# A change to a kernel

A Trainium2 kernel in raw Bass. Each change is traced through the code before it is run; then its result is given, and at the end why.

## The inputs

From the reference program:

~~~python
kernel_name = 'mk_sandwich_d1_jaxref_r8_2fe901'
~~~

The reference program's inputs, by name, type and shape:

~~~text
L0_attn_x: float32 [1, 2048, 128]
L0_attn_Wq: float32 [128, 128]
L0_attn_Wk: float32 [128, 128]
L0_attn_Wv: float32 [128, 128]
L0_attn_gq: float32 [8]
L0_attn_gk: float32 [8]
L0_attn_Wo: float32 [128, 128]
L0_attn_bo: float32 [128]
L0_attn_ln_w: float32 [128]
L0_attn_ln_b: float32 [128]
L0_ffn_ln_gamma: float32 [128]
L0_ffn_ln_beta: float32 [128]
L0_ffn_router_w: float32 [128, 8]
L0_ffn_gate_up_w: float32 [8, 128, 1024]
L0_ffn_down_w: float32 [8, 512, 128]
L0_ffn_shared_gate_up_w: float32 [128, 256]
L0_ffn_shared_down_w: float32 [128, 128]
~~~

## The kernel

This version passes the check below. Parts that the changes do not touch are left out, as marked.

~~~python
from contextlib import ExitStack
import concourse.bass as bass
from concourse import mybir
P = 128
T = 2048
D = 128
H = 16
HD = D // H
SLOTS = 4
G = 4
NG = H // G
TB = 512
SUB = TB // P
NB = T // TB
ST = T // P
E = 8
F = 512
FC = F // P
NQKV = 3 * D + H
NT = 15
NU = NT + 1
WE = 2 * F + FC * D
GS, DS = 3, 5
ROUNDS = NG * ST
LAG = 3
THRESH, SHARP, EPS, NORM_EPS = 0.29514, 15.0, 1e-5, 1e-12
QK_SCALE = 64.0
RSQRT_MAGIC = 1597463007.0
F32 = mybir.dt.float32
F32R = mybir.dt.float32r
F16 = mybir.dt.float16
BF16 = mybir.dt.bfloat16
I32 = mybir.dt.int32
# ... lines 34 to 42 left out
NCONST, NVEC = C_TILE + NT, 5 + HD + 3 * D
K_IDENT, K_UNDER, K_ONES = 0, P, 2 * P
# ... lines 45 to 54 stand in the diff
PROLOGUE = [("tokens", 0), ("project", 0), ("square", 0), ("tokens", 1), ("project", 1), ("high", 0),
            ("square", 1), ("turn", 0), ("tokens", 2), ("rounds", 1), ("high", 1), ("project", 2),
# ... lines 57 to 63 left out
PARTS = [(u, part) for u in range(1, NU) for part in (0, 1, 2)] + [(u, 1) for u in range(NU, NU + LAG)]
CARRIED_PARTS = PARTS[LAST_PART + 1 - FIRST_PART:]
def parts_in(i, k):
    parts = [(i - 1, *CARRIED_PARTS[n])
             for n, at in enumerate(CARRIED) if at == k and i > 1]
    parts += [(i, 0, part) for part, at in SHARED_PARTS.items() if at == k]
    if FIRST_PART <= k <= LAST_PART:
        parts.append((i, *PARTS[k - FIRST_PART]))
    return parts if i > 0 else []
def build(nc, x, wqkv, vecs, consts, ident16, wo, router, gu, down, out):
    ctx = ExitStack()
    with ctx:
        def sb(name, shape, dt=F32):
            return ctx.enter_context(nc.sbuf_tensor(name, shape, dt))
        def sem(name):
            return ctx.enter_context(nc.semaphore(name))
# ... lines 80 to 86 left out
        vg = sb("vg", [P, ST, H, HD])
# ... lines 88 to 101 left out
        gu_ring = sb("gu_ring", [P, GS, 4 * F], F16)
        dn_ring = sb("dn_ring", [P, DS, 2 * FC * D], F16)
# ... lines 104 to 124 left out
        pause = sb("pause", [P, 1])
# ... lines 126 to 134 left out
        place = sb("place", [P, SUB, E])
# ... lines 136 to 149 left out
        y_out = work[:, 14 * TB:14 * TB + NT * D].rearrange("p (n d) -> p n d", d=D)
        xg = work[:, 18 * TB:18 * TB + NT * D].bitcast(F16).rearrange("p (n d) -> p n d", d=2 * D)
        def gu_in(e):
            return work[:, e * WE:e * WE + (2 * F if e < E else 2 * P)]
        def down_in(e):
            return work[:, e * WE + 2 * F:(e + 1) * WE] if e < E else work[:, e * WE + 2 * P:e * WE + 3 * P]
# ... lines 156 to 161 stand in the diff
                return pro_ctx.enter_context(nc.sbuf_tensor(name, shape, dt))
            x_sb = scratch("x_sb", [P, ST, D])
# ... lines 164 to 181 left out
        gu_dram = nc.dram_tensor("gu_dram", (E, P, 4 * F), F16).ap()
        dn_dram = nc.dram_tensor("dn_dram", (E, P, 2 * FC * D), F16).ap()
# ... lines 184 to 187 left out
        AV = ctx.enter_context(nc.psum_tensor("AV", [P, TB], F32))
        GB = ctx.enter_context(nc.psum_tensor("GB", [P, TB], F32))
        UO = ctx.enter_context(nc.psum_tensor("UO", [P, 2, TB], F32))
        UB, OB = UO[:, 0, :], UO[:, 1, :]
# ... lines 192 to 210 left out
        weights_saved = [sem(f"weights_saved{n}") for n in range(GS)]
        mask_ready = sem("mask_ready")
        rank_mm = sem("rank_mm")
        slot_ready = sem("slot_ready")
# ... lines 215 to 217 left out
        tiles_in = [sem(f"tiles_in{n}") for n in range(3)]
        tile_mm = sem("tile_mm")
# ... lines 220 to 225 stand in the diff
        setup = sem("setup")
        pro = sem("pro")
# ... lines 228 to 245 left out
        av_mm = sem("av_mm")
        gateb_mm = sem("gateb_mm")
# ... lines 248 to 253 stand in the diff
        router_mm = sem("router_mm")
        diff_ready = sem("diff_ready")
        twt_ready = sem("twt_ready")
        gate_mm = sem("gate_mm")
        up_mm = sem("up_mm")
        gate_clipped = sem("gate_clipped")
        prod_ready = sem("prod_ready")
        sg_ready = sem("sg_ready")
        hid_ready = sem("hid_ready")
        hid_high = sem("hid_high")
        hid_split = sem("hid_split")
        down_mm = sem("down_mm")
        out_ready = sem("out_ready")
        out_saved = sem("out_saved")
        def late(i):
            return i == NB
        def gate_bank(i, u):
            return S[:, 0, :] if late(i) and u % 2 else GB[:]
        def up_bank(i, u):
            return (S[:, 1, :] if u % 2 else UB) if late(i) else GB[:]
# ... lines 274 to 282 stand in the diff
            return min(u + 2, NT)
        def tile_group(t):
# ... lines 285 to 287 left out
        def score_banks(i, k, half):
            pair = score_pair(2 * (i * ROUNDS + k) + half)
            return UO[:] if pair == 2 else S[:, 2 * pair:2 * pair + 2, :]
# ... lines 291 to 306 stand in the diff
            def count(self, ins):
                self.n += 1
# ... lines 309 to 316 left out
        def wait(eng, s, value):
            if not isinstance(value, int) or value > 0:
                eng.wait_ge(s, value)
        block = ctx.enter_context(nc.Block())
        @block.sync
        def _(sp):
# ... lines 323 to 327 left out
            for e in range(E + 1):
                sp.dma_start(gu_in(e), gu[:, e * 2 * F:e * 2 * F + (2 * F if e < E else 2 * P)]).then_inc(in_weights[e // 3], 16)
                sp.dma_start(down_in(e), down[:, e * FC * D:(e + 1) * FC * D if e < E else e * FC * D + D]).then_inc(in_weights[e // 3], 16)
            sp.wait_ge(cleared, 1)
            sp.dma_start(xs_dram.rearrange("(n p) d -> p n d", p=P),
                         gu_ring[:].rearrange("p n d -> p (n d)")[:, 0:NT * 2 * D].rearrange("p (n d) -> p n d", d=2 * D)).then_inc(xs_cleared, 16)
# ... lines 334 to 336 left out
            def stage(i, g):
                sp.wait_ge(gateb_mm, i * NG + g + 1)
                sp.wait_ge(score_mm, 2 * (i * ROUNDS + (g + 1) * ST))
                sp.dma_start(qT[:, g, :], q_dram[i + 1, :, g, :]).then_inc(q_staged[g], 16)
            def residual(i):
                wait(sp, out_ready, i - 2)
                sp.dma_start(x1[i % 2], x[:, (i - 1) * SUB:i * SUB, :]).then_inc(in_x1, 16)
            def save_weights(e):
                sp.wait_ge(weights_split, e + 1)
# ... lines 346 to 361 stand in the diff
                    sp.wait_ge(scattered, i * 2 * SUB * 16)
                    wait(sp, tile_mm, (i - 1) * NT)
                sp.dma_start(xg[:, t0:t1, :], xs_dram[t0 * P:t1 * P, :].rearrange("(n p) d -> p n d", p=P)).then_inc(tiles_in[n], 16)
            def save_y(i, t):
                if t == 0:
                    wait(sp, y_gathered[i % 2], (i - 1) // 2 * 2 * SUB * 16)
                sp.wait_ge(y_ready, (i - 1) * NU + t + 2)
                sp.dma_start(ys_dram[i % 2][t * P:(t + 1) * P, :], y_out[:, t, :]).then_inc(y_saved, 16)
            def save_result(i):
                sp.wait_ge(out_ready, i)
                sp.dma_start(out[:, (i - 1) * SUB:i * SUB, :], result).then_inc(out_saved, 16)
# ... lines 373 to 378 stand in the diff
                        save_y(i - 1, NT - 5 + t)
                if i > 1:
                    save_y(i - 1, NT - 2)
                load_tiles(i, 0)
                if i > 1:
                    save_y(i - 1, NT - 1)
                load_tiles(i, 1)
                load_tiles(i, 2)
                for t in range(3, NT):
# ... lines 388 to 411 left out
            for n in range(GS):
                sp.wait_ge(weights_saved[n], len(range(n, E, GS)) * 32)
            for i in range(1, NB + 1):
# ... lines 415 to 422 stand in the diff
            for g in range(NG):
                sp.wait_ge(q_staged[g], (NB - 1) * 16)
        @block.gpsimd
        def _(pool):
            nc.gpsimd.memset(gu_ring[:].rearrange("p n d -> p (n d)")[:, 0:NT * 2 * D], 0.0).then_inc(cleared, 1)
            for b in range(NB):
                for done, src, dst in ((hi_ready, (0, 0), HIGH_AGAIN), (lo_ready, LOW_SLOT, LOW_AGAIN)):
                    for w in (0, 1):
                        pool.wait_ge(done, b * 2 + w + 1)
                        nc.gpsimd.tensor_scalar(split[:, w, :, dst[w], :], split[:, w, :, src[w], :], 1.0, 0.0,
                                                ALU.mult, ALU.add).then_inc(repeated, 1)
            def scatter(i, pairs):
                if pairs[0] == 0:
                    pool.wait_ge(slot_ready, i)
                    pool.wait_ge(row_ready, i * 2)
                    if i == 1:
                        pool.wait_ge(xs_cleared, 16)
                    for n in range(3):
                        wait(pool, tiles_in[n], (i - 1) * 16)
                for n in pairs:
                    nc.gpsimd.indirect_dma_start(
                        xs_dram, bass.IndirectOffsetOnAxis(ap=slot[:, i % 2, n:n + 1], axis=0),
                        xrow[:, n % SUB, :], None).then_inc(scattered, 16)
            def gather(i, pairs):
                if pairs[0] == 0:
                    pool.wait_ge(y_saved, i * NT * 16)
                    if i == 1:
                        pool.wait_ge(q_saved, NB * 16)
                    if not late(i):
                        wait(pool, out_ready, i - 1)
                for n in pairs:
                    nc.gpsimd.indirect_dma_start(
                        (y_last if late(i) else y_tok)[:, n // SUB, n % SUB, :], None, ys_dram[i % 2],
                        bass.IndirectOffsetOnAxis(ap=slot[:, i % 2, n:n + 1], axis=0)).then_inc(y_gathered[i % 2], 16)
            def product(i, u):
                n = (i - 1) * NU + u
                pool.wait_ge(prod_ready, n + 1)
# ... lines 460 to 463 left out
            for i in range(1, NB + 1):
                if i == 1:
                    scatter(i, range(8))
                elif late(i):
                    scatter(i, range(8))
                    product(i - 1, NU - 2)
                    product(i - 1, NU - 1)
# ... lines 471 to 479 stand in the diff
                        gather(i - 1, (u - 1,))
                    elif 1 < i < NB and 1 <= u <= SUB:
# ... lines 482 to 484 left out
        def _(act):
# ... lines 486 to 489 left out
            def transposed(b):
                act.wait_ge(hT_mm, b + 1)
                wait(act, qkv_mm, b * SUB)
                nc.scalar.activation(hT, UB, ACT.Copy).then_inc(hT_ready, 1)
            def project(b):
                if b >= 2:
                    act.wait_ge(lo_ready, 2 * b - 2)
                for j in range(SUB):
                    act.wait_ge(qkv_mm, b * SUB + j + 1)
                    nc.scalar.activation(raw[b % 2][:, j, :], (GB, OB)[j % 2][:, 0:NQKV], ACT.Copy).then_inc(raw_ready, 1)
# ... lines 500 to 519 left out
            def tile_copied(i, t):
                act.wait_ge(tile_mm, (i - 1) * NT + t + 1)
                act.wait_ge(up_mm, (i - 1) * NU + t - 1 if t >= 3 else (i - 2) * NU + t + NT - 1)
                nc.scalar.activation(xT[:, t % 3, :], tile_bank(i, t), ACT.Copy).then_inc(tile_turned, 1)
            def hidden_high(i, c):
                n = (i - 1) * NU + c
                act.wait_ge(hid_ready, n + 1)
                if n >= LAG:
                    act.wait_ge(down_mm, n - LAG + 1)
                nc.scalar.activation(hid_hi[:, n % LAG], hid[c % 2], ACT.Copy).then_inc(hid_high, 1)
# ... lines 530 to 533 left out
            def sigmoids(i, k):
                for half in (0, 1):
                    act.wait_ge(score_mm, i * 2 * ROUNDS + 2 * k + half + 1)
# ... lines 537 to 563 left out
            for u, part in CARRIED_PARTS:
                if part == 0:
                    silu(NB - 1, u)
            for u in range(NU + 1):
                if u < NU:
                    silu(NB, u)
                for t in turned_with(u):
                    tile_copied(NB, t)
                if u > 0:
                    hidden_high(NB, u - 1)
        @block.tensor
        def _(pe):
            pe.wait_ge(in_qkv, 16)
            pe.wait_ge(in_const, 3 * 16)
            def turn_hidden(b, turned):
                pe.wait_ge(h_ready, b * SUB + SUB)
                wait(pe, qk_copied, 4 * turned)
                wait(pe, hT_ready, b)
# ... lines 582 to 584 left out
            def project_qkv(b, turned):
# ... lines 586 to 588 left out
                wait(pe, qk_copied, 4 * turned)
                for j in range(SUB):
                    wait(pe, raw_ready, max(b * SUB + j - 1, 0))
                    bank, h, n = (GB, OB)[j % 2], hT[:, j * P:(j + 1) * P], 2 * D + H
                    nc.tensor.matmul(bank[:, 0:n], lnb_all[:], w_qkv[:, 0:n], start=True, stop=False)
                    nc.tensor.matmul(bank[:, 0:n], h, w_scaled[:], start=False, stop=True)
                    nc.tensor.matmul(bank[:, n:NQKV], h, w_qkv[:, n:NQKV], start=True, stop=True).then_inc(qkv_mm, 1)
            def turn_qk(b, projected, tokens):
# ... lines 597 to 599 left out
                for n in range(4):
# ... lines 601 to 604 left out
                    bank = (UB, OB)[n % 2][:].bitcast(F16)
                    for gg in (0, 1):
                        for j in range(SUB):
                            first = j * H + (2 * (n % 2) + gg) * G
# ... lines 609 to 612 left out
            def scores(i, k):
# ... lines 614 to 618 left out
                for j in range(G):
                    if j % 2 == 0:
                        wait(pe, sig_done, scores_before(2 * (i * ROUNDS + k) + j // 2))
# ... lines 622 to 628 left out
            def values(i, k):
                g, s = k // ST, k % ST
                if s == 0:
                    wait(pe, coll_ready, i * NG + g)
                if i == 0:
                    pe.wait_ge(vg_ready, s // SUB + 1)
                for j in range(G):
                    if j % 2 == 0:
                        pe.wait_ge(sig_done, i * 2 * ROUNDS + 2 * k + j // 2 + 1)
                    mm = nc.tensor.matmul(AV[32 * j:32 * j + HD, :], vg[:, s, G * g + j, :], res[:, k % 2, j, :],
                                          start=s == 0, stop=s == ST - 1)
                mm.then_inc(av_mm, 1)
            def gate_rows(i, g, readers):
# ... lines 642 to 645 left out
                nc.tensor.matmul(GB[:], gm_b[:], qT[:, g, :], start=False, stop=True).then_inc(gateb_mm, 1)
# ... lines 647 to 671 left out
            def free(readers):
                for s, value in readers:
                    wait(pe, s, value)
# ... lines 675 to 684 left out
            def turn_tile(i, t):
                pe.wait_ge(tiles_in[tile_group(t)], i * 16)
                if t >= 2 and late(i):
                    pe.wait_ge(tile_turned, (i - 1) * NT + t - 1)
                for w in (0, 1):
                    mm = nc.tensor.transpose(tile_bank(i, t)[:, w * P:(w + 1) * P], xg[:, t, w * P:(w + 1) * P], id16[:, K_IDENT:K_IDENT + P])
                mm.then_inc(tile_mm, 1)
            def three_passes(bank, w_hi, w_lo, v_hi, v_lo, first=True, last=True):
# ... lines 693 to 703 stand in the diff
                    mm = three_passes(bank[:, f], g[:, 0, w, f], g[:, 1, w, f], v[:, 0:P], v[:, P:2 * P])
                return mm
            def gate(i, u, readers):
                n, m = (i - 1) * NU + u, (i - 1) * NT + u - 1
                free(readers)
                if u == 0:
                    pe.wait_ge(xn_ready, i * 3)
# ... lines 711 to 723 stand in the diff
                free(readers)
                pe.wait_ge(hid_split, n + 1)
                for j in range(SUB):
                    t = slice(j * P, (j + 1) * P)
                    mm = three_passes(shared_bank(i)[:, j * D:(j + 1) * D], hid_hi[:, n % LAG, t], hid_lo[:, n % LAG, t],
                                      dn_shared[:, 0:D], dn_shared[:, D:2 * D])
                mm.then_inc(down_mm, 1)
                return [(y_ready, n + 1)]
            def hidden_out(i, u, readers):
# ... lines 733 to 740 stand in the diff
                                      c == 0, c == FC - 1)
                mm.then_inc(down_mm, 1)
                return [(y_ready, n + 1)]
            def turn_tiles(i, u, readers):
                free(readers)
                for t in turned_with(u):
                    turn_tile(i, t)
                return [(tile_turned, (i - 1) * NT + turned_until(u))]
            def unit_part(i, u, part, readers):
                if part == 0:
                    return gate(i, u, readers)
                if part == 2:
                    return up(i, u, readers)
                read = []
                if u > LAG:
                    read += hidden_out(i, u - LAG, readers)
                if turned_with(u):
                    read += turn_tiles(i, u, [] if u > LAG else readers)
                return read
            def rounds(i, experts, first=0):
                readers = [(gateb_copied, i * NG)] if experts else [(qk_copied, 4 * NB)]
                for k in range(first, ROUNDS):
                    parts = parts_in(i, k)
                    scores(i, k)
# ... lines 765 to 778 stand in the diff
                        project_first(i, k - PROJECT_ROUND, readers)
                    if k > 0:
                        values(i, k - 1)
                    elif i > 0:
                        values(i - 1, ROUNDS - 1)
                    if (i, LAG, 1) in parts:
                        readers = shared_out(i, readers)
                    for j, u, part in parts[1:]:
                        readers = unit_part(j, u, part, readers)
                    if k in GATE_ROUNDS:
                        g = GATE_ROUNDS.index(k)
                        gate_rows(i, g, readers)
                        readers = [(gateb_copied, i * NG + g + 1)]
            def late_out(i, u):
                n = (i - 1) * NU + u
# ... lines 794 to 800 stand in the diff
                    turn_hidden(b, turned)
                    tokens += 1
                elif what == "project":
                    project_qkv(b, turned)
                    projected += 1
                elif what == "turn":
                    turn_qk(b, projected, tokens)
                    turned += 1
                elif what == "rounds":
# ... lines 810 to 814 left out
            rounds(0, False, done)
            for i in range(1, NB):
# ... lines 817 to 838 stand in the diff
        def _(dve):
            v = nc.vector
            v.memset(sig_bias[:], -SHARP * THRESH).then_inc(setup, 1)
            v.memset(AV[:], 0.0).then_inc(setup, 1)
            v.memset(pause[:], 0.0).then_inc(out_saved, 16)
            s_var, s_t, s_fac = (small[:, n, :] for n in range(3))
            def stats(link, src, first=0, count=SUB):
# ... lines 846 to 863 left out
            def norms(j0, j1):
# ... lines 865 to 868 left out
                if j0 == 0:
                    dve.wait_ge(in_const, 3 * 16)
                    v.tensor_copy(lnb_all[:], col(V_LNB).to_broadcast([P, P])).then_inc(setup, 1)
                link(v.tensor_tensor(fac2[:, j0:j1], fac12[:, 1, j0:j1], var12[:, 1, j0:j1], ALU.mult))
                link(v.tensor_tensor(fac2[:, j0:j1], fac2[:, j0:j1], fac12[:, 0, j0:j1], ALU.mult))
            def tokens(b):
                wait(dve, hT_mm, b)
# ... lines 876 to 884 left out
            def gate_weights():
# ... lines 886 to 893 left out
                v.scalar_tensor_tensor(out=gm_a[:], in0=const_sb[:, C_MB:C_MB + P], scalar=gq_parts[:, 3:4], in1=gm_t[:],
                                       op0=ALU.mult, op1=ALU.add).then_inc(setup, 1)
                v.tensor_scalar(gm_b[:], const_sb[:, C_MA:C_MA + P], gq_parts[:, 4:5], None, ALU.mult).then_inc(setup, 1)
            def unit(b):
# ... lines 898 to 906 left out
                v.tensor_tensor(heads[b % 2], heads[b % 2], rn_t[:].rearrange("p (s n) -> p s n", s=SUB).unsqueeze(3)
                                .to_broadcast([P, SUB, 2 * H, HD]), ALU.mult).then_inc(unit_ready, 1)
# ... lines 909 to 936 left out
            def collapse(i, g):
                dve.wait_ge(av_mm, i * ROUNDS + (g + 1) * ST)
                dve.wait_ge(gateb_copied, i * NG + g + 1)
                if g == 0:
                    wait(dve, proj_mm, i)
                v.tensor_tensor(coll[:, g, :], AV[:], gate_q[:], ALU.mult).then_inc(coll_ready, 1)
            def attention_out(i, link):
                dve.wait_ge(proj_mm, i)
                sums = []
                for j in range(SUB + 1):
                    if j < SUB:
                        link.count(v.tensor_tensor(tok[:, j, :], GB[:, j * D:(j + 1) * D], vec_sb[:, V_BO:V_BO + D], ALU.add))
                        sums.append(link.n)
                    if j > 0:
# ... lines 951 to 957 stand in the diff
                for j in range(SUB):
                    ins = v.tensor_scalar(tok[:, j, :], tok[:, j, :], mv[:, j, 0:1], s_fac[:, j:j + 1], ALU.subtract, ALU.mult)
# ... lines 960 to 962 left out
                        link(ins)
# ... lines 964 to 969 stand in the diff
                    ins = v.tensor_scalar(tok[:, j, :], x1[i % 2][:, j, :], mv[:, j, 0:1], s_fac[:, j:j + 1], ALU.subtract, ALU.mult)
# ... lines 971 to 974 left out
            def expert_in(i):
                dve.wait_ge(n2_mm, i)
                v.tensor_scalar(xnT, GB[:], scale(S_GAM), scale(S_BET), ALU.mult, ALU.add).then_inc(xn_ready, 1)
            def shared_in(i):
                dve.wait_ge(xn_ready, i * 3 - 2)
                v.tensor_copy(xn_hi[:], xnT).then_inc(xn_ready, 1)
                dve.wait_ge(xn_ready, i * 3 - 1)
                v.tensor_tensor(xn_lo[:], xnT, xn_hi[:], ALU.subtract).then_inc(xn_ready, 1)
# ... lines 983 to 986 left out
            def rows_split(i):
                wait(dve, scattered, (i - 1) * 2 * SUB * 16)
# ... lines 989 to 991 left out
            def choose(i, link):
# ... lines 993 to 1008 left out
                for n in (0, 1):
                    link(v.tensor_tensor(hot[:, n], iota.unsqueeze(1).to_broadcast([P, SUB, E]),
                                         topf[:, :, n:n + 1].to_broadcast([P, SUB, E]), ALU.is_equal))
                v.tensor_tensor(mask[:], hot[:, 0], hot[:, 1], ALU.add).then_inc(mask_ready, 1)
            def places(i, link):
# ... lines 1014 to 1016 left out
                link(v.tensor_tensor(full[:], GB[:, SUB * E:(SUB + 1) * E].unsqueeze(2).to_broadcast([P, E, SUB]),
                                     k4.unsqueeze(1).to_broadcast([P, E, SUB]), ALU.is_gt))
                link(v.tensor_reduce(tiles[:], full[:], AX_X, ALU.add))
# ... lines 1020 to 1027 stand in the diff
                link(v.tensor_tensor(over[:], const_sb[:, C_TILE:C_TILE + NT].unsqueeze(2).to_broadcast([P, NT, E]),
                                     ends[:].unsqueeze(1).to_broadcast([P, NT, E]), ALU.is_ge))
                link(v.tensor_reduce(tilef[:], over[:], AX_X, ALU.add))
                v.tensor_scalar(tile_e[:, i % 2, :], tilef[:], float(E - 1), None, ALU.min).then_inc(tile_ready, 1)
            def hidden(i, u, part):
                n = (i - 1) * NU + u
                if part == 0:
                    dve.wait_ge(gate_mm, n + 1)
                    if n >= 2:
                        dve.wait_ge(sg_ready, n - 1)
                    v.tensor_scalar(gate_c[u % 2], gate_bank(i, u), scale(S_HI), scale(S_LO), ALU.min, ALU.max).then_inc(gate_clipped, 1)
                else:
                    dve.wait_ge(up_mm, n + 1)
                    dve.wait_ge(gate_clipped, n + 1)
                    if n >= 2:
                        dve.wait_ge(hid_ready, n - 1)
                    v.scalar_tensor_tensor(out=prod[u % 2], in0=gate_c[u % 2], scalar=scale(S_PROD), in1=up_bank(i, u),
                                           op0=ALU.mult, op1=ALU.mult).then_inc(prod_ready, 1)
            def hidden_low(i, u):
                n = (i - 1) * NU + u
                if not late(i):
                    dve.wait_ge(hid_ready, n + 1)
                    if n >= LAG:
                        dve.wait_ge(down_mm, n - LAG + 1)
                    v.tensor_copy(hid_hi[:, n % LAG], hid[u % 2]).then_inc(hid_high, 1)
                dve.wait_ge(hid_high, n + 1)
                v.tensor_tensor(hid_lo[:, n % LAG], hid[u % 2], hid_hi[:, n % LAG], ALU.subtract).then_inc(hid_split, 1)
            def tile_copied(i, t):
                dve.wait_ge(tile_mm, (i - 1) * NT + max(t + 1, 2))
                if t >= 3 or i > 1:
                    dve.wait_ge(up_mm, (i - 1) * NU + t - 1 if t >= 3 else (i - 2) * NU + t + NT - 1)
                v.tensor_copy(xT[:, t % 3, :], tile_bank(i, t)).then_inc(tile_turned, 1)
            def outputs(i, u):
                dve.wait_ge(down_mm, (i - 1) * NU + u + 1)
                if u == 0:
                    v.tensor_scalar(acc[i % 2], shared_bank(i).rearrange("p (s d) -> p s d", s=SUB), scale(S_OUT), None, ALU.mult).then_inc(y_ready, 1)
                    return
                if u == 1:
                    wait(dve, y_saved, (i - 1) * NT * 16)
                v.tensor_scalar(y_out[:, u - 1, :], y_bank(i, u), scale(S_OUT), None, ALU.mult).then_inc(y_ready, 1)
            def drain(i, n):
                if n < 2:
                    hidden_low(i, NU - 2 + n)
                outputs(i, NU - LAG + n)
            def unit_part(i, u, part):
                if part == 0:
                    hidden(i, u, 0)
                elif part == 1:
                    if not late(i):
                        for t in turned_with(u):
# ... lines 1078 to 1086 stand in the diff
            def weight_max(e):
                if e % 3 == 0:
# ... lines 1089 to 1091 left out
            def bound_all():
                link.after(link.n)
                link.count(v.tensor_reduce(bound[:, 1:3], wmax[:], AX_X, ALU.max))
                link(v.tensor_reduce(bound[:, 0:1], vec_sb[:, V_GAM:V_BET + 1], AX_X, ALU.add, apply_absolute_value=True))
# ... lines 1096 to 1119 left out
            def split_weights(e):
                if e < E:
# ... lines 1122 to 1124 left out
                    if e >= GS:
                        dve.wait_ge(weights_saved[e % GS], e // GS * 32)
# ... lines 1127 to 1142 left out
            def finish(i, link, step):
                y = y_last if late(i) else y_tok
                if step in (0, 1):
                    dve.wait_ge(y_gathered[i % 2], (i + 1) // 2 * 2 * SUB * 16)
                    for j in range(SUB):
                        link.count(v.scalar_tensor_tensor(out=acc[i % 2][:, j, :], in0=y[:, step, j, :], scalar=twt[:, i % 2, step, j:j + 1],
                                                          in1=acc[i % 2][:, j, :], op0=ALU.mult, op1=ALU.add))
                    link.after(link.n)
                if step == 2:
# ... lines 1152 to 1164 stand in the diff
                dve.wait_ge(gateb_mm, i * NG + g + 1)
                wait(dve, coll_ready, i * NG + g)
                v.tensor_scalar(gate_q[:], GB[:], 1.0 / QK_SCALE, None, ALU.mult).then_inc(gateb_copied, 1)
            def rounds(i, experts):
                for k in range(ROUNDS):
                    if experts:
# ... lines 1171 to 1175 left out
                            choose(i, link)
                            rows_scaled(i, link)
# ... lines 1178 to 1186 stand in the diff
                        if k == BOUND_ROUND:
                            bound_all()
# ... lines 1189 to 1193 left out
                        collapse(i, k // ST - 1)
                    elif k == 0 and i > 0:
# ... lines 1196 to 1203 stand in the diff
            collapse(NB - 1, NG - 1)
            attention_out(NB, link)
            expert_in(NB)
            choose(NB, link)
# ... lines 1208 to 1223 stand in the diff
    a = {k[3:]: np.asarray(v) for k, v in inputs.items()}
    f = np.float32
    rows = np.arange(P)
    same_head = rows[:, None] // 32 == rows[None, :] // 32
    first = (rows[:, None] % 32) < 16
    consts = np.concatenate([np.eye(P), same_head & first, same_head & ~first,
# ... lines 1230 to 1266 left out
~~~

## The check

Each version is built for the chip and then run in the instruction-level simulator with its race detector on. The run must end, and the outputs must be finite and agree with the reference within bounds. A version can fail by a data race, a semaphore race, a deadlock, NaN or inf, wrong values, a read of memory that it has not written, or a refusal by the build. The simulator fills memory that was never written with NaN and refuses most reads of bytes that still belong to an earlier tile.

## Change 1, to the kernel above

~~~diff
--- before.py
+++ after.py
@@ -45,10 +45,11 @@
 S_X, S_W, S_D, S_HI, S_LO, S_SIG, S_PROD, S_OUT, S_GAM, S_BET, S_RX = range(11)
 X_TOP, HID_BITS = 14, 22
 OUT_ROUND, TURN_ROUND, ROUTE_ROUND, RANK_ROUND = 1, 8, 9, 11
-FINISH_ROUND = 36
-FIRST_PART, LAST_PART = 22, 60
-CARRIED = (10, 12, 13, 14, 15, 16, 17, 18, 19)
-SHARED_PARTS = {0: 17, 2: 20, 1: 21}
+FINISH_ROUNDS = (37, 38, 40, 41, 43, 44, 46)
+FIRST_PART, LAST_PART = 23, 60
+CARRIED = (5, 12, 13, 14, 15, 16, 17, 18, 19, 20)
+SPLIT_SHARED_ROUND = 13
+SHARED_PARTS = {0: 21, 1: 21, 2: 22}
 PROJECT_ROUND = LAST_PART + 1
 GATE_ROUNDS = (ST - 1, 2 * ST - 1, 3 * ST - 1, LAST_PART)
 MAX_ROUND, BOUND_ROUND, SCALE_ROUND, SPLIT_ROUND = 17, 26, 29, 33
@@ -156,6 +157,9 @@
         kT = sb("kT", [P, NG, T], F16)
         res = sb("res", [P, 2, G, TB])
         y_last = res[:, 0, 0:2, :].rearrange("p n (s d) -> p n s d", d=D)
+        kT_rows, res_rows, vg_rows = kT[:].rearrange("p g t -> p (g t)"), res[:].rearrange("p n g t -> p (n g t)").bitcast(F16), vg[:].rearrange("p s h d -> p (s h d)").bitcast(F16)
+        gu_more = [kT_rows[:, n * 4 * F:(n + 1) * 4 * F] for n in range(4)] + [res_rows[:, n * 4 * F:(n + 1) * 4 * F] for n in (2, 3)]
+        dn_more = [vg_rows[:, n * 2 * FC * D:(n + 1) * 2 * FC * D] for n in range(4)]
         NQK = 2 * SUB * H
         with ExitStack() as pro_ctx:
             def scratch(name, shape, dt=F32):
@@ -220,6 +224,8 @@
         tile_turned = sem("tile_turned")
         gu_loaded = [sem(f"gu_loaded{n}") for n in range(GS)]
         dn_loaded = [sem(f"dn_loaded{n}") for n in range(DS)]
+        gu_extra = [sem(f"gu_extra{n}") for n in range(len(gu_more))]
+        dn_extra = [sem(f"dn_extra{n}") for n in range(len(dn_more))]
         y_ready = sem("y_ready")
         y_saved = sem("y_saved")
         y_gathered = [sem(f"y_gathered{n}") for n in (0, 1)]
@@ -248,6 +254,8 @@
         gateb_copied = sem("gateb_copied")
         coll_ready = sem("coll_ready")
         proj_mm = sem("proj_mm")
+        proj_read = sem("proj_read")
+        place_ready = sem("place_ready")
         n2_ready = sem("n2_ready")
         n2_mm = sem("n2_mm")
         xn_ready = sem("xn_ready")
@@ -274,9 +282,27 @@
         def shared_bank(i):
             return UB if late(i) else GB[:]
         def y_bank(i, u):
-            return ((OB if u % 2 else AV[:]) if late(i) else GB[:])[:, 0:D]
+            return ((OB if u % 2 else AV[:]) if late(i) or (i == NB - 1 and u >= NU - LAG) else GB[:])[:, 0:D]
         def tile_bank(i, t):
             return S[:, 2 + t % 2, :].bitcast(F16)[:, 0:2 * P] if late(i) else GB[:].bitcast(F16)[:, (2 + t % 2) * 2 * P:(3 + t % 2) * 2 * P]
+        def place_of(i, t, ring, loaded, more, extra, first):
+            if late(i) and first <= t < first + len(more):
+                return more[t - first], extra[t - first], 16
+            m = (i - 1) * NT + (t - len(more) if late(i) and t >= first else t)
+            return ring[:, m % len(loaded), :], loaded[m % len(loaded)], (m // len(loaded) + 1) * 16
+        def reader_of(i, t, depth, more, first):
+            if late(i) and first <= t < first + len(more):
+                return 0
+            v = (t - len(more) if late(i) and t >= first else t) - depth
+            if v < 0:
+                i, v = i - 1, v + NT
+            elif late(i) and v >= first:
+                v += len(more)
+            return (i - 1) * NU + v + 2 if i > 0 else 0
+        def gu_place(i, t):
+            return place_of(i, t, gu_ring, gu_loaded, gu_more, gu_extra, 1)
+        def dn_place(i, t):
+            return place_of(i, t, dn_ring, dn_loaded, dn_more, dn_extra, 0)
         def turned_with(u):
             return (0, 1) if u == 0 else tuple(range(u + 1, min(u + 2, NT)))
         def turned_until(u):
@@ -291,16 +317,18 @@
         def turned_bank(b, n):
             dst = (q_out if b else qT[:]) if n < 2 else kT[:, :, b * TB:(b + 1) * TB]
             return dst[:, 2 * (n % 2):2 * (n % 2) + 2, :], (UB, OB)[n % 2].bitcast(F16).rearrange("p (g t) -> p g t", g=2)
-        def rsqrt(link, v, y, t):
-            link(nc.vector.tensor_scalar(t.bitcast(I32), v.bitcast(I32), 1, None, ALU.logical_shift_right))
-            link(nc.vector.tensor_scalar(y.bitcast(I32), t.bitcast(I32), -1.0, RSQRT_MAGIC, ALU.mult, ALU.add))
-            link(nc.vector.tensor_tensor(t, y, y, ALU.mult))
-            link(nc.vector.tensor_tensor(t, t, v, ALU.mult))
-            link(nc.vector.scalar_tensor_tensor(out=t, in0=t, scalar=-10.0 / 3, in1=t, op0=ALU.add, op1=ALU.mult))
-            link(nc.vector.scalar_tensor_tensor(out=y, in0=t, scalar=5.0, in1=y, op0=ALU.add, op1=ALU.mult))
-            link(nc.vector.scalar_tensor_tensor(out=t, in0=y, scalar=-0.5 * 0.375 ** 3, in1=y, op0=ALU.mult, op1=ALU.mult))
-            link(nc.vector.tensor_tensor(t, t, v, ALU.mult))
-            link(nc.vector.scalar_tensor_tensor(out=y, in0=t, scalar=1.5 * 0.375, in1=y, op0=ALU.add, op1=ALU.mult))
+        def rsqrt(link, v, y, t, halves=(0, 1)):
+            if 0 in halves:
+                link(nc.vector.tensor_scalar(t.bitcast(I32), v.bitcast(I32), 1, None, ALU.logical_shift_right))
+                link(nc.vector.tensor_scalar(y.bitcast(I32), t.bitcast(I32), -1.0, RSQRT_MAGIC, ALU.mult, ALU.add))
+                link(nc.vector.tensor_tensor(t, y, y, ALU.mult))
+                link(nc.vector.tensor_tensor(t, t, v, ALU.mult))
+                link(nc.vector.scalar_tensor_tensor(out=t, in0=t, scalar=-10.0 / 3, in1=t, op0=ALU.add, op1=ALU.mult))
+            if 1 in halves:
+                link(nc.vector.scalar_tensor_tensor(out=y, in0=t, scalar=5.0, in1=y, op0=ALU.add, op1=ALU.mult))
+                link(nc.vector.scalar_tensor_tensor(out=t, in0=y, scalar=-0.5 * 0.375 ** 3, in1=y, op0=ALU.mult, op1=ALU.mult))
+                link(nc.vector.tensor_tensor(t, t, v, ALU.mult))
+                link(nc.vector.scalar_tensor_tensor(out=y, in0=t, scalar=1.5 * 0.375, in1=y, op0=ALU.add, op1=ALU.mult))
         class Steps:
             def __init__(self, eng, s, base):
                 self.eng, self.s, self.base, self.n = eng, s, base, 0
@@ -346,16 +374,15 @@
                 sp.dma_start(gu_dram[e], gu_ring[:, e % GS, :]).then_inc(weights_saved[e % GS], 16)
                 sp.dma_start(dn_dram[e], dn_ring[:, e % GS, :]).then_inc(weights_saved[e % GS], 16)
             def load_weights(i, t):
-                m = (i - 1) * NT + t
                 e = sp.value_load(tile_e[0:1, i % 2, t:t + 1], min_val=0, max_val=E - 1)
-                if m >= GS:
-                    n = m - GS
-                    sp.wait_ge(up_mm, n // NT * NU + n % NT + 2)
-                sp.dma_start(gu_ring[:, m % GS, :], gu_dram[bass.ds(e, 1)].rearrange("o p n -> p (o n)")).then_inc(gu_loaded[m % GS], 16)
-                if m >= DS:
-                    n = m - DS
-                    sp.wait_ge(down_mm, n // NT * NU + n % NT + 2)
-                sp.dma_start(dn_ring[:, m % DS, :], dn_dram[bass.ds(e, 1)].rearrange("o p n -> p (o n)")).then_inc(dn_loaded[m % DS], 16)
+                if late(i) and t == 0:
+                    sp.wait_ge(av_mm, NB * ROUNDS)
+                wait(sp, up_mm, reader_of(i, t, GS, gu_more, 1))
+                to, loaded, _ = gu_place(i, t)
+                sp.dma_start(to, gu_dram[bass.ds(e, 1)].rearrange("o p n -> p (o n)")).then_inc(loaded, 16)
+                wait(sp, down_mm, reader_of(i, t, DS, dn_more, 0))
+                to, loaded, _ = dn_place(i, t)
+                sp.dma_start(to, dn_dram[bass.ds(e, 1)].rearrange("o p n -> p (o n)")).then_inc(loaded, 16)
             def load_tiles(i, n):
                 t0, t1 = ((0, 2), (2, 8), (8, NT))[n]
                 if n == 0:
@@ -373,6 +400,20 @@
             def experts(i, attention):
                 staged = 0
                 sp.wait_ge(tile_ready, i)
+                if late(i):
+                    for t in range(5):
+                        load_weights(i, t)
+                    for n in range(3):
+                        load_tiles(i, n)
+                    for t in range(5):
+                        save_y(i - 1, NT - 5 + t)
+                        load_weights(i, 5 + t)
+                    for t in range(10, NT):
+                        load_weights(i, t)
+                        save_y(i, t - 10)
+                    for t in range(5, NT):
+                        save_y(i, t)
+                    return
                 for t in range(3):
                     load_weights(i, t)
                     if i > 1:
@@ -415,8 +456,6 @@
                 experts(i, i < NB - 1)
                 if i < NB:
                     residual(i + 1)
-            for t in range(NT - 5, NT):
-                save_y(NB, t)
             save_result(NB - 1)
             save_result(NB)
             sp.wait_ge(out_saved, 16 * (NB + 1))
@@ -471,9 +510,8 @@
                 else:
                     scatter(i, (0, 1, 2, 3))
                     product(i - 1, NU - 2)
-                    scatter(i, (4, 5))
+                    scatter(i, (4, 5, 6, 7))
                     product(i - 1, NU - 1)
-                    scatter(i, (6, 7))
                 for u in range(NU if late(i) else NU - 2):
                     product(i, u)
                     if late(i) and 1 <= u <= 2 * SUB:
@@ -693,11 +731,11 @@
                 for n, (w, v) in enumerate(((w_hi, v_hi), (w_hi, v_lo), (w_lo, v_hi))):
                     mm = nc.tensor.matmul(bank, w, v, start=first and n == 0, stop=last and n == 2)
                 return mm
-            def expand(bank, u, m, w):
+            def expand(bank, u, i, w):
                 if u == 0:
                     g = gu_shared[:].rearrange("p (h w n) -> p h w n", h=2, w=2)
                     return three_passes(bank, g[:, 0, w, :], g[:, 1, w, :], xn_hi[:], xn_lo[:])
-                g = gu_ring[:, m % GS, :].rearrange("p (h w n) -> p h w n", h=2, w=2)
+                g = gu_place(i, u - 1)[0].rearrange("p (h w n) -> p h w n", h=2, w=2)
                 v = xT[:, (u - 1) % 3, :]
                 for c in range(FC):
                     f = slice(c * P, (c + 1) * P)
@@ -711,13 +749,13 @@
                     pe.wait_ge(weights_split, E + 1)
                 else:
                     pe.wait_ge(tile_turned, m + 1)
-                    pe.wait_ge(gu_loaded[m % GS], (m // GS + 1) * 16)
-                expand(gate_bank(i, u), u, m, 0).then_inc(gate_mm, 1)
+                    pe.wait_ge(*gu_place(i, u - 1)[1:])
+                expand(gate_bank(i, u), u, i, 0).then_inc(gate_mm, 1)
                 return [(gate_clipped, n + 1)]
             def up(i, u, readers):
                 n, m = (i - 1) * NU + u, (i - 1) * NT + u - 1
                 free(readers)
-                expand(up_bank(i, u), u, m, 1).then_inc(up_mm, 1)
+                expand(up_bank(i, u), u, i, 1).then_inc(up_mm, 1)
                 return [(prod_ready, n + 1)]
             def shared_out(i, readers):
                 n = (i - 1) * NU
@@ -733,8 +771,8 @@
                 n, m = (i - 1) * NU + u, (i - 1) * NT + u - 1
                 free(readers)
                 pe.wait_ge(hid_split, n + 1)
-                pe.wait_ge(dn_loaded[m % DS], (m // DS + 1) * 16)
-                w = dn_ring[:, m % DS, :].rearrange("p (h c d) -> p h c d", h=2, c=FC)
+                pe.wait_ge(*dn_place(i, u - 1)[1:])
+                w = dn_place(i, u - 1)[0].rearrange("p (h c d) -> p h c d", h=2, c=FC)
                 for c in range(FC):
                     t = slice(c * P, (c + 1) * P)
                     mm = three_passes(y_bank(i, u), hid_hi[:, n % LAG, t], hid_lo[:, n % LAG, t], w[:, 0, c, :], w[:, 1, c, :],
@@ -765,14 +803,16 @@
                     if experts:
                         if k == OUT_ROUND:
                             project_last(i)
+                            readers = [(proj_read, i)]
                         if k == TURN_ROUND:
+                            free(readers)
                             turn_tokens(i)
                         if k == ROUTE_ROUND:
                             route(i)
                             readers = [(diff_ready, i)]
                         if k == RANK_ROUND:
                             rank(i, readers)
-                            readers = [(slot_ready, i)]
+                            readers = [(place_ready, i)]
                     for j, u, part in parts[:1]:
                         readers = unit_part(j, u, part, readers)
                     if PROJECT_ROUND <= k < PROJECT_ROUND + NG - 1:
@@ -794,7 +834,7 @@
                 if u == 0:
                     shared_out(i, [(prod_ready, n + LAG)])
                 else:
-                    hidden_out(i, u, [(y_ready, n - 1)] if u >= 3 else [])
+                    hidden_out(i, u, [(y_ready, n - 1)])
             done, tokens, projected, turned = 0, 0, 0, 0
             for what, b in PROLOGUE:
                 if what == "tokens":
@@ -817,22 +857,26 @@
                 rounds(i, True)
             values(NB - 1, ROUNDS - 1)
             project_last(NB)
+            readers = unit_part(NB - 1, *CARRIED_PARTS[0], [(proj_read, NB)])
+            free(readers)
             turn_tokens(NB)
             route(NB)
             rank(NB, [(diff_ready, NB)])
-            readers = [(slot_ready, NB)]
-            for u, part in CARRIED_PARTS:
+            readers = [(place_ready, NB)]
+            for u, part in CARRIED_PARTS[1:-LAG]:
                 readers = unit_part(NB - 1, u, part, readers)
             for u in range(NU):
                 n = (NB - 1) * NU + u
                 gate(NB, u, readers if u == 0 else [(gate_clipped, n - 1)] if u >= 2 else [])
-                if u >= LAG:
+                if u == 0:
+                    up(NB, u, [])
+                if u < LAG:
+                    late_out(NB - 1, NU - LAG + u)
+                else:
                     late_out(NB, u - LAG)
+                turn_tiles(NB, u, [])
                 if u > 0:
-                    turn_tiles(NB, u, [])
-                up(NB, u, ([(prod_ready, n - 1)] if u > 0 else []) + ([(y_ready, (NB - 1) * NU + 1)] if u == LAG + 1 else []))
-                if u == 0:
-                    turn_tiles(NB, u, [])
+                    up(NB, u, [(prod_ready, n - 1)] + ([(y_ready, (NB - 1) * NU + 1)] if u == LAG + 1 else []))
             for u in range(NU - LAG, NU):
                 late_out(NB, u)
         @block.vector
@@ -951,7 +995,7 @@
                         link.after(sums[j - 1])
                         link.count(v.bn_stats(bst[:, j - 1, :], tok[:, j - 1, :]))
                 link.after(link.n)
-                dve.memset(pause[:], 0.0)
+                dve.memset(pause[:], 0.0).then_inc(proj_read, 1)
                 aggregate(link)
                 variance(link, s_var, 0, SUB, False)
                 rsqrt(link, s_var, s_fac, s_t)
@@ -964,6 +1008,8 @@
                 dve.wait_ge(in_x1, i * 16)
                 link(v.tensor_tensor(x1[i % 2], tok[:], x1[i % 2], ALU.add))
                 stats(link, lambda j: x1[i % 2][:, j, :])
+                if i > 1:
+                    unit_part(i - 1, *CARRIED_PARTS[0])
                 variance(link, s_var, 0, SUB, True)
                 rsqrt(link, s_var, s_fac, s_t)
                 for j in range(SUB):
@@ -1020,8 +1066,9 @@
                 link(v.tensor_tensor(upto[:], tiles[:].unsqueeze(1).to_broadcast([P, E, E]), under, ALU.mult))
                 link(v.tensor_reduce(ends[:], upto[:], AX_X, ALU.add))
                 link(v.tensor_tensor(starts[:], ends[:], tiles[:], ALU.subtract))
-                link(v.scalar_tensor_tensor(out=place[:], in0=starts[:].unsqueeze(1).to_broadcast([P, SUB, E]), scalar=float(P),
-                                            in1=GB[:, 0:SUB * E].rearrange("p (s e) -> p s e", s=SUB), op0=ALU.mult, op1=ALU.add))
+                v.scalar_tensor_tensor(out=place[:], in0=starts[:].unsqueeze(1).to_broadcast([P, SUB, E]), scalar=float(P),
+                                       in1=GB[:, 0:SUB * E].rearrange("p (s e) -> p s e", s=SUB), op0=ALU.mult, op1=ALU.add).then_inc(place_ready, 1)
+                dve.wait_ge(place_ready, i)
                 link(v.tensor_tensor(picked[:], hot[:], place[:].unsqueeze(1).to_broadcast([P, 2, SUB, E]), ALU.mult))
                 link(v.tensor_reduce(slotf[:], picked[:].rearrange("p n s e -> p (n s) e"), AX_X, ALU.add))
                 v.tensor_copy(slot[:, i % 2, :], slotf[:]).then_inc(slot_ready, 1)
@@ -1078,9 +1125,15 @@
                             tile_copied(i, t)
                         if u > LAG:
                             outputs(i, u - LAG)
-                    if 2 <= u < NU + 2:
+                    if late(i) and u < LAG:
+                        outputs(i - 1, NU - LAG + u)
+                    elif late(i):
+                        outputs(i, u - LAG)
+                    if late(i) and u < 2:
+                        hidden_low(i - 1, NU - 2 + u)
+                    elif 2 <= u < NU + 2:
                         hidden_low(i, u - 2)
-                    if u == LAG or u > LAG and late(i):
+                    if u == LAG and not late(i):
                         outputs(i, u - LAG)
                 else:
                     hidden(i, u, 2)
@@ -1152,13 +1205,15 @@
                     stats(link, lambda j: acc[i % 2][:, j, :])
                 if step == 3:
                     variance(link, s_var, 0, SUB, False)
-                    rsqrt(link, s_var, s_fac, s_t)
+                    rsqrt(link, s_var, s_fac, s_t, (0,))
                 if step == 4:
+                    rsqrt(link, s_var, s_fac, s_t, (1,))
+                if step == 5:
                     for j in range(SUB):
                         link.count(v.tensor_scalar(acc[i % 2][:, j, :], acc[i % 2][:, j, :], mv[:, j, 0:1], s_fac[:, j:j + 1],
                                                    ALU.subtract, ALU.mult))
                     link.after(link.n)
-                if step == 5:
+                if step == 6:
                     dve.wait_ge(out_saved, i * 16)
                     v.tensor_tensor(result, acc[i % 2], x1[i % 2], ALU.add).then_inc(out_ready, 1)
             def gates(i, g):
@@ -1178,9 +1233,11 @@
                         if k == RANK_ROUND:
                             rows_split(i)
                             places(i, link)
+                        for j, u, part in parts_in(i, k):
+                            if k != CARRIED[0]:
+                                unit_part(j, u, part)
+                        if k == SPLIT_SHARED_ROUND:
                             shared_in(i)
-                        for j, u, part in parts_in(i, k):
-                            unit_part(j, u, part)
                     else:
                         if MAX_ROUND <= k < MAX_ROUND + E + 1:
                             weight_max(k - MAX_ROUND)
@@ -1196,8 +1253,8 @@
                         collapse(i - 1, NG - 1)
                     if k in GATE_ROUNDS:
                         gates(i, GATE_ROUNDS.index(k))
-                    if i > 1 and FINISH_ROUND <= k < FINISH_ROUND + 6:
-                        finish(i - 1, link, k - FINISH_ROUND)
+                    if i > 1 and k in FINISH_ROUNDS:
+                        finish(i - 1, link, FINISH_ROUNDS.index(k))
             rounds(0, False)
             for i in range(1, NB):
                 rounds(i, True)
@@ -1208,16 +1265,17 @@
             rows_scaled(NB, link)
             rows_split(NB)
             places(NB, link)
-            shared_in(NB)
-            for u, part in CARRIED_PARTS:
+            for u, part in CARRIED_PARTS[1:-LAG]:
                 unit_part(NB - 1, u, part)
+                if u == NU - 2 and part == 0:
+                    shared_in(NB)
             for u in range(NU):
                 for part in (0, 2, 1) if u == 0 else (0, 1, 2):
                     unit_part(NB, u, part)
             for n in range(LAG):
                 drain(NB, n)
             for i in (NB - 1, NB):
-                for step in range(6):
+                for step in range(7):
                     finish(i, link, step)
 def _layout(inputs):
     import numpy as np
~~~

### Trace

**Step 1. The hunks in order.**
- Constants: `FINISH_ROUNDS` has seven entries, `FIRST_PART` becomes 23, `CARRIED` grows to ten rounds starting at 5, and shared parts move to 21, 21, 22.
- `gu_more` overlays `kT` and `res`; `dn_more` overlays `vg`.
- New semaphores: `gu_extra`, `dn_extra`, `proj_read`, `place_ready`.
- `y_bank` gives block 3, units 13 to 15, the banks OB and AV.
- `place_of` and `reader_of` map weight slots.
- `rsqrt` is split in halves.
- SP: `load_weights` is rewritten, `experts` gets a late branch, and the tail saves are removed.
- Pool: the scatter grouping changes.
- PE: slot lookups, reader lists, one carried unit before `turn_tokens(NB)`, and block 3's last three outputs inside the NB loop.
- DVE: `proj_read`, a carried unit inside `attention_out`, `place_ready`, late branches in `unit_part`, a moved `shared_in`, and seven finish steps.

**Step 2. Part schedule.** `PARTS` has 45 + 3 = 48 entries. `CARRIED_PARTS = PARTS[38:]` is (13,2), (14,0), (14,1), (14,2), (15,0), (15,1), (15,2), (16,1), (17,1), (18,1). That is ten, matching `CARRIED`. Round 5 takes (13,2), and `[1:-LAG]` keeps (14,0) to (15,2). The counts agree.

**Step 3. Does the up of unit 13 overwrite GB too early?** At k=1 PE sets `readers = [(proj_read, i)]`, and `up` frees it at k=5. DVE raises `proj_read` on the `pause` memset after `link.after(link.n)`, so the counted reads of `GB` into `tok` have been waited for. `turn_tokens` then does `free(readers)` on `prod_ready`, which DVE raises inside `attention_out`. The bank is handed over each time.

**Step 4. Overlay sizes.** `kT` holds 4·2048 = 8192 fp16, four slots of 2048. `res` viewed as fp16 holds 8192; slots 2 and 3 are `res[:, 1]`, while `y_last` uses `res[:, 0]`. `vg` holds 16·16·8 = 2048 fp32, or 4096 fp16, four slots of 1024. All are inside their tensors. For t=0 SP waits `av_mm >= NB * ROUNDS` = 256, the last `values`. That waits on `sig_done` for both halves, so scores, sigmoids and value reads are over before any overlay write.

**Step 5. Slot arithmetic, block 4.** GS=3: t=0 has m=45, slot 0, target 256; its reader is 2·16+12+2 = 46, unit 13 of block 3, that is tile 12 (m=42). t=1 to 6 go to overlays. t=7 has m=46 and reader tile 13. t=10 has v=1, moved to 7, reader 57, unit 8, the user of m=46. DS=5: t=4 has m=45 and reader 44, tile 10 of block 3; t=9 has v=0, moved to 4, reader 54. Each names the previous holder of its slot.

**Step 6. Can SP deadlock in the late branch?** Tile loads come before the saves. The load of t=8 waits `down_mm` 48, unit 15 of block 3, which PE runs at u=2, while gates up to u=5 need only t ≤ 4. The `dn` load of t=9 waits unit 5 of block 4, run at u=8; gate 9 needs only t=8. t=14 waits up of unit 12 and down of unit 10, run at u=12 and u=13, before gate 15. `outputs(4,1)` needs all block 3 saves, which unit 15's output at u=2 permits. No cycle appears.

**Step 7. Banks in the NB loop.** `late_out(3,13)` writes OB, `late_out(3,14)` AV, `late_out(3,15)` OB after `y_ready` 46. `late_out(4,1)` waits 48, which covers unit 15's read of OB. `late_out(4,0)` writes UB after `prod_ready` 51, and `up(4)` returns to UB after `y_ready` 49. AV's last earlier reader is the final collapse, before the projection. The order holds.

**Step 8. `place_ready`.** The instruction that reads `GB[:, 0:SUB * E]` raises it, and the earlier `GB` read in `full` was linked. DVE waits `place_ready` before `picked`. The narrower release covers the printed readers.

**Step 9. Who raises `hid_high` now?** For blocks below NB, DVE's `hidden_low` raises it: `v.tensor_copy(hid_hi[:, n % LAG], hid[u % 2]).then_inc(hid_high, 1)`. For block 4, ACT's `hidden_high` raises it. Both count on one semaphore. Before the change DVE ran (16,1) and (17,1), with `hidden_low(3,14)` and `hidden_low(3,15)`, before issuing any block 4 unit. ACT's first increment depended on DVE's later `prod_ready` 49.

Now the DVE order is: u=0: clip(4,0), prod(4,0), outputs(3,13), `hidden_low(3,14)`; u=1: clip(4,1), outputs(3,14), `hidden_low(3,15)`. The last has n=47: copy raises the count nominally to 48, then `dve.wait_ge(hid_high, 48)`, then the subtraction reading `hid_hi[:, 2]`.

ACT's `hidden_high(4,0)` has n=48. Its waits are `hid_ready >= 49` and `down_mm >= 46`. `prod_ready` 49 is raised at DVE u=0, and `down_mm` 46 is `late_out(3,13)` at PE u=0. Neither depends on `hidden_low(3,15)`.

**Step 10. Is there an indirect order?** ACT is in order: `silu(4,1)` and the copy of tile 2 stand before `hidden_high(4,0)`. `gate_clipped` 50 is raised before DVE reaches `hidden_low(3,15)`. Tile 2 is turned at PE u=1 after `late_out(3,14)`, which needs `hid_split` 47, only `hidden_low(3,14)`. The up count tile 2 needs is 2·16+2+14 = 48, block 3's last up. Pool's wait lines in `product` are left out; two `hid` buffers require release of (3,14), `hid_split` 47, before product(4,0). That orders unit 14, not unit 15.

So ACT's increment and DVE's increment for n=47 are unordered. With the count at 47, ACT's arrival makes 48 and meets DVE's wait while the copy into `hid_hi[:, 2]` may be in flight. The Trainium skill states for VectorE that consecutive same-engine instructions do not make a read-after-write safe without a semaphore, so this wait carries the dependency. The suspicion stands: two different increments can meet one wait.

**Step 11. Remaining places.** `tile_turned` also changes from DVE to ACT, but DVE's last is at (13,1), round 60, far before. `y_ready` stays on DVE. `proj_read` gets one increment per block. The seven finish steps match seven rounds; `s_t` and `s_fac` are not rewritten by the printed lines between rounds 41 and 43.

**Step 12. Weighing.** Slots, banks and the SP order close on printed lines. The `hid_high` counter does not: its ordering came from finishing block 3's low halves before block 4, and that is what was moved. The missing order also makes the copy and subtraction a possible data race, but the first complaint should be about the semaphore with two unordered incrementers. The only reservation is the unseen wait lines in `product` and `silu`. The forecast is a semaphore race on `hid_high` at the start of the last block.

Verdict before the run: it fails with a semaphore race (chance of passing: 8 in 100).

### Result

The version failed with a semaphore race.

~~~text
SemaphoreRace: DVE (I-12120) waits for semaphore $195 hid_high >= 48, which can be met by DVE (I-12118) (incremented it to 48) and also by Activation (I-3359) (incremented it to 49): on hardware the wait may pass after either.
~~~

## Trying a fix

Steps 9 and 10 found this fault: DVE I-12118 is the copy of `hidden_low(3, 15)`, n=47, and I-12120 waits for its 48. ACT I-3359, `hidden_high(4, 0)`, can increment first. Its increment needs ordering after that wait, which `hid_split` 48 proves.

~~~diff
--- before.py
+++ after.py
@@ -563,4 +563,6 @@
                 n = (i - 1) * NU + c
                 act.wait_ge(hid_ready, n + 1)
+                if c == 0:
+                    act.wait_ge(hid_split, n)
                 if n >= LAG:
                     act.wait_ge(down_mm, n - LAG + 1)
~~~

For n=48, ACT now waits for the subtraction that follows DVE's wait for 48. That subtraction needs `hid_ready` 48 and `down_mm` 47 through `outputs(3, 14)`, and PE reaches the latter without `hid_high` 49, so no cycle appears. Later increments come from ACT alone. The main risk is a second fault in the overlays or banks, or in unprinted waits of `product` and `silu`; the printed order favours a pass. Chance of passing: 80 in 100.

The patched version passed the check.

The run confirms that a `hid_split` 48 wait on ACT closes the reported race and that no second fault shows in the simulator; the patched version was not run on a chip. It cures the fault and keeps the interleaving. The sentence that ACT's increment needs ordering after that wait asks for more than is needed: order after the copy's increment to 48 would do, so `act.wait_ge(hid_high, n)` in the same place is another mend, not run here. With the patch as run, ACT's first copy can no longer overlap the (3,15) subtraction.

## Why change 1 failed

The deciding rule is the checker's: for a wait for at least a count, an uncounted increment is safe when it is ordered after the wait or after the increments that the wait counted. Here it was ordered after neither.

In the starting kernel, DVE ran (16,1) and (17,1) before any block 4 unit, so `prod_ready` 49 came after this wait.

A chip could be harmed: an early ACT increment releases the subtraction while the copy into `hid_hi[:, 2]` is in flight. The Trainium skill, on VectorE, says same-engine read-after-write without a semaphore can read stale data.

The trace in hindsight. Steps 9 and 10 decided it, and both hold. Recounting gives 10 carried parts, readers 46, 57, 44 and 54, and `av_mm` 256, as written.

Step 10 inferred Pool's buffer release from left-out lines, and step 12 kept `product` and `silu` as a reservation; the message settles that they do not order the pair. The copy-and-subtract race named in step 12 is a consequence of the same fault. The patched version keeps DVE's copy and closes that race too, since ACT's increment now follows the subtraction. The slot, bank and SP-order closings agree with the patched version, which keeps that code.

To carry over. When a change interleaves the tail of one block with the next and a counting semaphore changes its incrementing engine between them, check that the new engine's first increment is ordered after the old engine's last wait, or after the increments which that wait counts.
